# Order of the rotary products against the squaring pass in the q/k preparation loop

A Trainium2 kernel in raw Bass, reviewed for correctness before it was run.

## The reference

~~~python
import numpy as np
import jax
import jax.numpy as jnp
def _softmax(x, axis=-1):
    return jax.nn.softmax(x, axis=axis)
def _gelu(x):
    return jax.nn.gelu(x, approximate=True)
def _silu(x):
    return jax.nn.silu(x)
def _sigmoid(x):
    return jax.nn.sigmoid(x)
def _layernorm(x, axis=-1, eps=1e-05):
    m = jnp.mean(x, axis=axis, keepdims=True)
    v = jnp.var(x, axis=axis, keepdims=True)
    return (x - m) / jnp.sqrt(v + eps)
def _scatter_add(tgt, idx, src, axis=0):
    return tgt.at[idx].add(src)
def _segment_sum(src, seg, n):
    return jax.ops.segment_sum(src, seg, n)
kernel_name = 'mk_seq_postln_d1_jaxref_r8_45a0e1'
def setup_inputs(seed: int=0):
    np.random.seed(seed)
    _w = jnp.asarray
    def _L0_attn_setup():
        import jax, jax.numpy as jnp
        import numpy as np
        DIM = 128
        NUM_HEADS = 16
        HEAD_DIM = DIM // NUM_HEADS
        EPS = 1e-06
        def _apply_rope(q, k):
            B, N, H, D = q.shape
            half = D // 2
            freqs = 1.0 / 1250 ** (jnp.arange(0, half, dtype=jnp.float32) / half)
            t = jnp.arange(N, dtype=jnp.float32)
            freqs = jnp.outer(t, freqs)
            emb = jnp.concatenate([freqs, freqs], axis=-1)
            cos = jnp.cos(emb)[None, :, None, :]
            sin = jnp.sin(emb)[None, :, None, :]
            def rot(x):
                x1, x2 = (x[..., :half], x[..., half:])
                return jnp.concatenate([-x2, x1], axis=-1)
            return (q * cos + rot(q) * sin, k * cos + rot(k) * sin)
        def _rmsnorm(x, scale):
            var = jnp.mean(jnp.square(x.astype(jnp.float32)), axis=-1, keepdims=True)
            return (x * jax.lax.rsqrt(var + EPS) * scale).astype(x.dtype)
        key = jax.random.key(seed)
        ks = jax.random.split(key, 6)
        B, N = (4, 256)
        x = jax.random.normal(ks[0], (B, N, DIM), dtype=jnp.float32)
        lim_qkv = float(np.sqrt(6.0 / (DIM + 3 * DIM)))
        w_qkv = jax.random.uniform(ks[1], (DIM, 3 * DIM), jnp.float32, -lim_qkv, lim_qkv)
        q_scale = jnp.ones((HEAD_DIM,), jnp.float32)
        k_scale = jnp.ones((HEAD_DIM,), jnp.float32)
        lim_p = float(np.sqrt(6.0 / (DIM + DIM)))
        w_proj = jax.random.uniform(ks[2], (DIM, DIM), jnp.float32, -lim_p, lim_p)
        b_proj = jnp.zeros((DIM,), jnp.float32)
        return {'x': x, 'w_qkv': w_qkv, 'q_scale': q_scale, 'k_scale': k_scale, 'w_proj': w_proj, 'b_proj': b_proj}
    _L0_attn_in = _L0_attn_setup()
    def _L0_ffn_setup():
        import jax, jax.numpy as jnp
        import numpy as np
        D_IN, D_HID = (128, 512)
        def _ternary(key, shape):
            return jax.random.randint(key, shape, -1, 2).astype(jnp.float32)
        def _tlin(x, w, s):
            return jnp.einsum('bsi,oi->bso', x, w) * s
        key = jax.random.key(seed)
        ks = jax.random.split(key, 12)
        inv = lambda fan: 1.0 / np.sqrt(fan).astype(np.float32)
        return {'x': jax.random.normal(ks[0], (4, 256, D_IN), dtype=jnp.float32), 'w1_w': _ternary(ks[1], (D_HID, D_IN)), 'w1_s': jax.random.uniform(ks[2], (D_HID,), dtype=jnp.float32) * inv(D_IN), 'w2_w': _ternary(ks[3], (D_HID, D_IN)), 'w2_s': jax.random.uniform(ks[4], (D_HID,), dtype=jnp.float32) * inv(D_IN), 'h1_w': _ternary(ks[5], (D_HID, D_HID)), 'h1_s': jax.random.uniform(ks[6], (D_HID,), dtype=jnp.float32) * inv(D_HID), 'h2_w': _ternary(ks[7], (D_HID, D_HID)), 'h2_s': jax.random.uniform(ks[8], (D_HID,), dtype=jnp.float32) * inv(D_HID), 'w3_w': _ternary(ks[9], (D_IN, D_HID)), 'w3_s': jax.random.uniform(ks[10], (D_IN,), dtype=jnp.float32) * inv(D_HID)}
    _L0_ffn_in = _L0_ffn_setup()
    _d = {'L0_attn_x': _L0_attn_in['x'], 'L0_attn_w_qkv': _L0_attn_in['w_qkv'], 'L0_attn_q_scale': _L0_attn_in['q_scale'], 'L0_attn_k_scale': _L0_attn_in['k_scale'], 'L0_attn_w_proj': _L0_attn_in['w_proj'], 'L0_attn_b_proj': _L0_attn_in['b_proj'], 'L0_ffn_w1_w': _L0_ffn_in['w1_w'], 'L0_ffn_w1_s': _L0_ffn_in['w1_s'], 'L0_ffn_w2_w': _L0_ffn_in['w2_w'], 'L0_ffn_w2_s': _L0_ffn_in['w2_s'], 'L0_ffn_h1_w': _L0_ffn_in['h1_w'], 'L0_ffn_h1_s': _L0_ffn_in['h1_s'], 'L0_ffn_h2_w': _L0_ffn_in['h2_w'], 'L0_ffn_h2_s': _L0_ffn_in['h2_s'], 'L0_ffn_w3_w': _L0_ffn_in['w3_w'], 'L0_ffn_w3_s': _L0_ffn_in['w3_s']}
    _x0 = _d['L0_attn_x']
    _d['L0_attn_x'] = jax.random.normal(jax.random.fold_in(jax.random.key(seed), 1), (2, 1024, 128), dtype=_x0.dtype)
    del _x0
    return _d
def reference(L0_attn_x, L0_attn_w_qkv, L0_attn_q_scale, L0_attn_k_scale, L0_attn_w_proj, L0_attn_b_proj, L0_ffn_w1_w, L0_ffn_w1_s, L0_ffn_w2_w, L0_ffn_w2_s, L0_ffn_h1_w, L0_ffn_h1_s, L0_ffn_h2_w, L0_ffn_h2_s, L0_ffn_w3_w, L0_ffn_w3_s):
    def _L0_attn_ref(x, w_qkv, q_scale, k_scale, w_proj, b_proj):
        import jax, jax.numpy as jnp
        import numpy as np
        DIM = 128
        NUM_HEADS = 16
        HEAD_DIM = DIM // NUM_HEADS
        EPS = 1e-06
        def _apply_rope(q, k):
            B, N, H, D = q.shape
            half = D // 2
            freqs = 1.0 / 1250 ** (jnp.arange(0, half, dtype=jnp.float32) / half)
            t = jnp.arange(N, dtype=jnp.float32)
            freqs = jnp.outer(t, freqs)
            emb = jnp.concatenate([freqs, freqs], axis=-1)
            cos = jnp.cos(emb)[None, :, None, :]
            sin = jnp.sin(emb)[None, :, None, :]
            def rot(x):
                x1, x2 = (x[..., :half], x[..., half:])
                return jnp.concatenate([-x2, x1], axis=-1)
            return (q * cos + rot(q) * sin, k * cos + rot(k) * sin)
        def _rmsnorm(x, scale):
            var = jnp.mean(jnp.square(x.astype(jnp.float32)), axis=-1, keepdims=True)
            return (x * jax.lax.rsqrt(var + EPS) * scale).astype(x.dtype)
        B, N, C = x.shape
        qkv = jnp.einsum('bnc,cd->bnd', x, w_qkv).reshape(B, N, 3, NUM_HEADS, HEAD_DIM)
        q, k, v = (qkv[:, :, 0], qkv[:, :, 1], qkv[:, :, 2])
        q = _rmsnorm(q, q_scale)
        k = _rmsnorm(k, k_scale)
        q, k = _apply_rope(q, k)
        q = q.astype(jnp.float32) * HEAD_DIM ** (-0.5)
        k = k.astype(jnp.float32)
        v = v.astype(jnp.float32)
        logits = jnp.einsum('bqhd,bkhd->bhqk', q, k)
        attn = jax.nn.softmax(logits, axis=-1)
        out = jnp.einsum('bhqk,bkhd->bqhd', attn, v).reshape(B, N, C)
        return jnp.einsum('bnc,cd->bnd', out, w_proj) + b_proj
    def _L0_ffn_ref(x, w1_w, w1_s, w2_w, w2_s, h1_w, h1_s, h2_w, h2_s, w3_w, w3_s):
        import jax, jax.numpy as jnp
        import numpy as np
        D_IN, D_HID = (128, 512)
        def _ternary(key, shape):
            return jax.random.randint(key, shape, -1, 2).astype(jnp.float32)
        def _tlin(x, w, s):
            return jnp.einsum('bsi,oi->bso', x, w) * s
        h = jax.nn.silu(_tlin(x, w1_w, w1_s)) * _tlin(x, w2_w, w2_s)
        h = jax.nn.gelu(_tlin(h, h1_w, h1_s), approximate=False)
        h = jax.nn.gelu(_tlin(h, h2_w, h2_s), approximate=False)
        return _tlin(h, w3_w, w3_s)
    x = L0_attn_x
    x = _layernorm(x + _L0_attn_ref(x, L0_attn_w_qkv, L0_attn_q_scale, L0_attn_k_scale, L0_attn_w_proj, L0_attn_b_proj), axis=-1)
    x = _layernorm(x + _L0_ffn_ref(x, L0_ffn_w1_w, L0_ffn_w1_s, L0_ffn_w2_w, L0_ffn_w2_s, L0_ffn_h1_w, L0_ffn_h1_s, L0_ffn_h2_w, L0_ffn_h2_s, L0_ffn_w3_w, L0_ffn_w3_s), axis=-1)
    return x
_drawn_inputs = setup_inputs
def setup_inputs(seed=0):
    import zlib
    import numpy as np
    out = dict(_drawn_inputs(seed))
    spreads = {'L0_attn_q_scale': (1.0, 0.6), 'L0_attn_k_scale': (1.0, 0.6), 'L0_attn_b_proj': (0.0, 0.1)}
    factors = {'L0_ffn_w1_w': 8.0,
     'L0_ffn_w1_s': 8.0,
     'L0_ffn_w2_w': 8.0,
     'L0_ffn_w2_s': 8.0,
     'L0_ffn_h1_w': 8.0,
     'L0_ffn_h1_s': 8.0,
     'L0_ffn_h2_w': 8.0,
     'L0_ffn_h2_s': 8.0,
     'L0_ffn_w3_w': 8.0,
     'L0_ffn_w3_s': 8.0}
    for name, (base, spread) in spreads.items():
        noise = np.random.default_rng([zlib.crc32(name.encode()), seed]).standard_normal(out[name].shape)
        drawn = base * np.exp(spread * noise) if base else spread * noise
        out[name] = jnp.asarray(drawn.astype(out[name].dtype))
    for name, factor in factors.items():
        out[name] = (out[name] * factor).astype(out[name].dtype)
    return out
~~~

## The kernel before

This version failed with a data race:

~~~text
PsumBankConflict: PSUM bank conflict (core 0): DVE READ(ps) and the earlier Activation READ(ps) both use PSUM bank 0, partitions 0-31, and nothing orders them: the earlier instruction is Activation instruction #1 and engine DVE is only synchronized with Activation instructions through #0. Two engines may not access one 2048-byte PSUM bank within the same 32-partition quadrant at the same time, reads included and whether or not their bytes overlap (here partitions 0-127 on Activation and 0-127 on DVE): the bank is one single-ported RAM per partition and the hardware does not arbitrate. On trn2 the NEFF runs to completion and NRT reports TRAINIUM_NC_ERROR_TYPE_PSUM_COLLISION (NRT_EXEC_COMPLETED_WITH_ERR, code 1004), a colliding read can return corrupted data and a colliding Activation or DVE write is mostly dropped; measured for every pairing of a PE write, an Activation read or write and a DVE read or write in one block, clean across quadrants and across banks. Order the two with a semaphore wait, or put them on different banks. (neuron-cc's scheduler fences such pairs, in a pass concourse does not run; Tile serializes the accesses to each PSUM bank.)
Prior Instruction I-2833 : ACT Activation wait:S[qk_proj]>=1 out=[dt.float32@probs_set:[[8192, 128], [1, 1024]]] in=[dt.float32@ps_set:[[4096, 128], [1, 1024]], 0, 1, 0] func=ActivationFunctionType.Square  update:S[sq_done]++1
[cut]
~~~

~~~python
from contextlib import ExitStack
import numpy as np
import concourse.bass as bass
from concourse import mybir
F32 = mybir.dt.float32
F32R = mybir.dt.float32r
BF16 = mybir.dt.bfloat16
I32 = mybir.dt.int32
ALU = mybir.AluOpType
ACT = mybir.ActivationFunctionType
AX = mybir.AxisListType
P = 128
BATCH, SEQ, DIM = 2, 1024, 128
HEADS, HD = 16, 8
TOK = BATCH * SEQ
HID = 512
CH = 512
NCH = TOK // CH
TILES = CH // P
HG = 4
NG = HEADS // HG
KT = SEQ // P
STEPS = NG * KT
PARTS = 3
MROW = PARTS * PARTS * HD
KROWS = 96
HM = HID // P
VW = HD + 1
EPS_RMS, EPS_LN = 1e-6, 1e-5
LOGIT_BOUND = 60.0
MIX_FIRST = 4
MIX_CHUNK = 26
CHAIN_CHUNK = 13
C_S1, C_S2, C_H1, C_H2, C_W3 = 0, 4, 8, 12, 16
C_Q, C_QS, C_K, C_KS = 17, 18, 19, 20
NCOL = 21
def wait(eng, sem, count):
    if isinstance(count, int) and count <= 0:
        return
    eng.wait_ge(sem, count)
def build(nc, x_t, x_n, w_qkv, cols, scale_rows, bias, w_proj, w1, w2, h1, h2, w3, cosines, sines, means, eye, out):
    ctx = ExitStack()
    with ctx:
        def sb(name, shape, dt):
            return ctx.enter_context(nc.sbuf_tensor(name, shape, dt))
        def sem(name):
            return ctx.enter_context(nc.semaphore(name))
        q_scr = nc.dram_tensor("q_scr", [HEADS, 5 * HD, TOK], BF16).ap()
        k_scr = nc.dram_tensor("k_scr", [HEADS, 3 * HD, TOK], BF16).ap()
        m_scr = nc.dram_tensor("m_scr", [PARTS, HEADS, TOK], BF16).ap()
        xT = sb("xT", [P, TOK], F32)
        xb = sb("xb", [P, NCH * TILES, P], F32)
        wq = sb("wq", [P, 5 * P], F32)
        col = sb("col", [P, NCOL], F32)
        rope = sb("rope", [P, 4 * CH], F32)
        cosT, sinT = rope[:, 0:SEQ], rope[:, SEQ:2 * SEQ]
        attnT, yT = rope[:, 0:CH], rope[:, CH:2 * CH]
        x1, yo = (rope[:, i * CH:(i + 1) * CH].rearrange("p (t c) -> p t c", t=TILES) for i in (2, 3))
        mean8 = sb("mean8", [P, P], F32)
        ident = sb("ident", [P, P], F32)
        bias_b = sb("bias_b", [P, P], F32)
        wp = sb("wp", [P, P], F32)
        srow = sb("srow", [1, 2 * HD], F32)
        flags = sb("flags", [1, 4], F32)
        flags_i = sb("flags_i", [1, 2], I32)
        eps_c = sb("eps_c", [P, 1], F32)
        ones_c = sb("ones_c", [P, 1], F32)
        mhalf = sb("mhalf", [P, TILES], F32)
        zero16 = sb("zero16", [PARTS * HEADS, CH], BF16)
        ka = sb("ka", [KROWS, 2, HG, SEQ], BF16)
        qa = sb("qa", [KROWS, 2, HG, CH], BF16)
        va = sb("va", [P, 2, KT, HG, VW], F32)
        v_all = sb("v_all", [P, BATCH, NG, KT, HG, VW], F32)
        probs = sb("probs", [P, 4, HG, CH], F32)
        parts = sb("parts", [P, 2, PARTS, 2 * CH], BF16)
        oT = sb("oT", [P, 2, CH], F32)
        rden = sb("rden", [P, TILES, HG], F32)
        attn = sb("attn", [P, TILES, P], F32)
        r1 = sb("r1", [P, TILES, P], F32)
        stats = sb("stats", [P, TILES, 6], F32)
        mv = sb("mv", [P, TILES, 2], F32)
        ve = sb("ve", [P, TILES], F32)
        rs = sb("rs", [P, TILES], F32)
        NW = 2 * HID + 2 * HM * HID + HM * P
        W1, W2, H1, H2, W3 = 0, HID, 2 * HID, 2 * HID + HM * HID, 2 * HID + 2 * HM * HID
        ffn = sb("ffn", [P, 3 * HM * CH], F32)
        w_raw = ffn[:, 0:NW]
        pre_a = ffn[:, 0:HM * CH]
        pre_b = ffn[:, HM * CH:2 * HM * CH]
        act_o = ffn[:, 2 * HM * CH:3 * HM * CH]
        w_hi = sb("w_hi", [P, NW], F32R)
        w_lo = sb("w_lo", [P, NW], F32R)
        x_hi = sb("x_hi", [P, CH], F32R)
        x_lo = sb("x_lo", [P, CH], F32R)
        g_hi = sb("g_hi", [P, HM, CH], F32R)
        g_lo = sb("g_lo", [P, HM, CH], F32R)
        prep = probs[:].rearrange("p a h q -> p (a h q)")
        W2K = 2 * CH
        sq, lnv, rinv, rot_a, rot_b, hn, res = (prep[:, i * W2K:(i + 1) * W2K] for i in range(7))
        ps = ctx.enter_context(nc.psum_tensor("ps", [P, 8, CH], F32))
        S_BANK, O_BANK, MIX_BANK = 0, 4, 6
        in_w = sem("in_w")
        in_x = [sem(f"in_x{t}") for t in range(NCH)]
        in_rope = sem("in_rope")
        in_small = sem("in_small")
        in_res = sem("in_res")
        in_ffn = sem("in_ffn")
        zeros_set = sem("zeros_set")
        consts = sem("consts")
        v_ones = sem("v_ones")
        rows_set = sem("rows_set")
        shift_zero = sem("shift_zero")
        qk_proj = sem("qk_proj")
        v_proj = sem("v_proj")
        sq_done = sem("sq_done")
        var_ready = sem("var_ready")
        ln_done = sem("ln_done")
        rinv_done = sem("rinv_done")
        rot_done = sem("rot_done")
        h_done = sem("h_done")
        p1_done = sem("p1_done")
        res_done = sem("res_done")
        p2_done = sem("p2_done")
        p3_done = sem("p3_done")
        v_evac = sem("v_evac")
        scr_out = [sem("scr_out0"), sem("scr_out1")]
        aug_in = [sem("aug_in0"), sem("aug_in1")]
        qk_ready = sem("qk_ready")
        exp_done = sem("exp_done")
        pv_done = sem("pv_done")
        o_ready = sem("o_ready")
        o_copied = sem("o_copied")
        mix_ready = sem("mix_ready")
        mix_free = sem("mix_free")
        attn_ready = sem("attn_ready")
        var1 = sem("var_eps_ready")
        rstd = sem("rstd_ready")
        x1_ready = sem("x1_ready")
        xs_ready = sem("x_split_ready")
        pre_ready = sem("pre_ready")
        act_done = sem("act_done")
        g_ready = sem("g_split_ready")
        yT_ready = sem("yT_ready")
        y_ready = sem("y_ready")
        stored = sem("stored")
        w_split = sem("w_split")
        lo_flag = sem("lo_flag")
        res_add = sem("res_add")
        chain = sem("chain")
        block = ctx.enter_context(nc.Block())
        def s_tile(u):
            return ps[:, S_BANK + 2 * (u % 2):S_BANK + 2 * (u % 2) + 2, :]
        @block.sync
        def _(sp):
            sp.dma_start(wq[:], w_qkv).then_inc(in_w, 16)
            for t in range(2):
                sp.dma_start(xT[:, t * CH:(t + 1) * CH], x_t[:, t * CH:(t + 1) * CH]).then_inc(in_x[t], 16)
            sp.dma_start(col[:], cols).then_inc(in_small, 16)
            sp.dma_start(mean8[:], means).then_inc(in_small, 16)
            sp.dma_start(cosT, cosines).then_inc(in_rope, 16)
            sp.dma_start(sinT, sines).then_inc(in_rope, 16)
            for t in range(2, NCH):
                sp.dma_start(xT[:, t * CH:(t + 1) * CH], x_t[:, t * CH:(t + 1) * CH]).then_inc(in_x[t], 16)
            sp.dma_start(ident[:], eye).then_inc(in_res, 16)
            sp.dma_start(bias_b[:], bias).then_inc(in_res, 16)
            sp.dma_start(wp[:], w_proj).then_inc(in_res, 16)
            sp.dma_start(xb[:], x_n.rearrange("(t p) c -> p t c", p=P)).then_inc(in_res, 16)
            sp.wait_ge(zeros_set, 1)
            for c in range(NCH):
                sp.dma_start(m_scr.rearrange("a h t -> (a h) t")[:, c * CH:(c + 1) * CH], zero16[:]).then_inc(shift_zero, 16)
            def store_parts(t):
                sp.wait_ge(p3_done, t + 1)
                for i in range(5):
                    sp.dma_start(q_scr[:, i * HD:(i + 1) * HD, t * CH:(t + 1) * CH],
                                 parts[:, t % 2, i % PARTS, 0:CH]).then_inc(scr_out[t % 2], 16)
                for i in range(PARTS):
                    sp.dma_start(k_scr[:, i * HD:(i + 1) * HD, t * CH:(t + 1) * CH],
                                 parts[:, t % 2, i, CH:2 * CH]).then_inc(scr_out[t % 2], 16)
            def load_group(c, g, first=False):
                slot = g % 2
                if not first:
                    sp.wait_ge(pv_done, (4 * c + g - 1) * KT)
                b = c // 2
                for s in range(PARTS):
                    sp.dma_start(ka[24 * s:24 * s + 24, slot],
                                 k_scr[HG * g:HG * g + HG, :, bass.ds(b * SEQ, SEQ)].rearrange("h r t -> r h t")).then_inc(aug_in[slot], 16)
                    sp.dma_start(qa[24 * s:24 * s + 24, slot],
                                 q_scr[HG * g:HG * g + HG, HD * s:HD * s + 24, bass.ds(c * CH, CH)].rearrange("h r t -> r h t")).then_inc(aug_in[slot], 16)
                sp.dma_start(qa[MROW:MROW + PARTS, slot],
                             m_scr[:, HG * g:HG * g + HG, bass.ds(c * CH, CH)]).then_inc(aug_in[slot], 16)
                vw = KT * HG * VW
                sp.dma_start(va[:, slot].rearrange("p k h v -> p (k h v)"),
                             v_all[:].rearrange("p b g k h v -> p (b g k h v)")[:, bass.ds(b * NG * vw + g * vw, vw)]).then_inc(aug_in[slot], 16)
            store_parts(0)
            store_parts(1)
            sp.wait_ge(v_ones, 1)
            sp.wait_ge(rows_set, 1)
            sp.wait_ge(shift_zero, 16 * NCH)
            sp.wait_ge(v_evac, 2)
            sp.wait_ge(scr_out[0], 128)
            sp.wait_ge(scr_out[1], 128)
            load_group(0, 0, True)
            load_group(0, 1, True)
            store_parts(2)
            store_parts(3)
            for src, at in ((w1, W1), (w2, W2), (w3, W3)):
                if at == W3:
                    sp.dma_start(w_raw[:, at:at + HM * P].rearrange("p (k o) -> p k o", k=HM),
                                 src.rearrange("(k p) o -> p k o", p=P)).then_inc(in_ffn, 16)
                else:
                    sp.dma_start(w_raw[:, at:at + HID], src).then_inc(in_ffn, 16)
            for src, at in ((h1, H1), (h2, H2)):
                sp.dma_start(w_raw[:, at:at + HM * HID].rearrange("p (k o) -> p k o", k=HM),
                             src.rearrange("(k p) o -> p k o", p=P)).then_inc(in_ffn, 16)
            load_group(0, 2)
            load_group(0, 3)
            sp.wait_ge(v_evac, 4)
            sp.wait_ge(scr_out[0], 256)
            sp.wait_ge(scr_out[1], 256)
            with sp.Fori(1, NCH) as c:
                for g in range(NG):
                    load_group(c, g)
        @block.gpsimd
        def _(pool):
            pool.memset(zero16[:], 0.0).then_inc(zeros_set, 1)
            pool.memset(mhalf[:], -0.5)
            pool.memset(va[:], 1.0)
            pool.memset(v_all[:], 1.0).then_inc(v_ones, 1)
            pool.wait_ge(in_res, 64)
            pool.tensor_tensor(xb[:], xb[:], bias_b[:, None, :].to_broadcast([P, NCH * TILES, P]), ALU.add).then_inc(res_add, 1)
            def rsqrt(n):
                pool.wait_ge(var1, n + 1)
                pool.tensor_tensor(rs[:], ve[:], mhalf[:], ALU.pow).then_inc(rstd, 1)
            def finish(c):
                rsqrt(2 * c)
                rsqrt(2 * c + 1)
                pool.wait_ge(y_ready, c + 1)
                pool.dma_start(out.rearrange("(t p) c -> p t c", p=P)[:, bass.ds(c * TILES, TILES), :], yo).then_inc(stored, 16)
            with pool.Fori(0, NCH) as c:
                finish(c)
            pool.wait_ge(stored, 16 * NCH)
        @block.tensor
        def _(pe):
            def prepare(t):
                pe.wait_ge(in_x[t], 16)
                wait(pe, rot_done, t)
                wait(pe, sq_done, t)
                for i in range(4):
                    mm = pe.matmul(ps[:, i, :], wq[:, i * P:(i + 1) * P], xT[:, t * CH:(t + 1) * CH], start=True, stop=True)
                mm.then_inc(qk_proj, 1)
                wait(pe, v_evac, t - 1)
                for i in range(TILES):
                    mm = pe.matmul(ps[:, 6 + t % 2, i * P:(i + 1) * P], xT[:, t * CH + i * P:t * CH + (i + 1) * P],
                                   wq[:, 4 * P:5 * P], start=True, stop=True)
                mm.then_inc(v_proj, 1)
                pe.wait_ge(sq_done, t + 1)
                wait(pe, ln_done, t)
                for i in range(2):
                    mm = pe.matmul(ps[:, 4 + i, :], mean8[:], sq[:, i * CH:(i + 1) * CH], start=True, stop=True)
                mm.then_inc(var_ready, 1)
            def logits(c, step, pair):
                g, kt = divmod(step, KT)
                slot = g % 2
                if kt == 0 and pair == 0:
                    pe.wait_ge(aug_in[slot], 128 * (2 * c + g // 2 + 1))
                u = 2 * step + pair
                wait(pe, exp_done, 64 * c + u - 1)
                for i in range(2):
                    h = 2 * pair + i
                    mm = pe.matmul(s_tile(u)[:, i, :], ka[:, slot, h, kt * P:(kt + 1) * P], qa[:, slot, h, :], start=True, stop=True)
                mm.then_inc(qk_ready, 1)
            def values(c, step):
                g, kt = divmod(step, KT)
                pe.wait_ge(exp_done, 64 * c + 2 * step + 2)
                if kt == 0:
                    wait(pe, o_copied, 4 * c + g - 1)
                for h in range(HG):
                    mm = pe.matmul(ps[32 * h:32 * h + VW, O_BANK + g % 2, :], va[:, g % 2, kt, h, :], probs[:, step % 4, h, :],
                                   start=(kt == 0), stop=(kt == KT - 1))
                mm.then_inc(pv_done, 1)
                if kt == KT - 1:
                    pe.nop().then_inc(o_ready, 1)
            use = [0, 0]
            def mix(base):
                n = use[1]
                use[1] += 1
                wait(pe, mix_free, base + n - 1)
                return ps[:, MIX_BANK + (n + use[0]) % 2, :]
            def o_transpose(base, c, g):
                bank = mix(base)
                pe.wait_ge(o_copied, 4 * c + g + 1)
                for i in range(TILES):
                    mm = pe.transpose(bank[:, i * P:(i + 1) * P], oT[:, g % 2, i * P:(i + 1) * P], ident[:])
                mm.then_inc(mix_ready, 1)
            def project(base, c, stage):
                if stage < 2:
                    bank = mix(base)
                    pe.wait_ge(attn_ready, 4 * c + 4)
                    for i in range(2):
                        mm = pe.transpose(bank[:, i * P:(i + 1) * P], attn[:, 2 * stage + i, :], ident[:])
                else:
                    pe.wait_ge(mix_free, base + use[1])
                    bank = mix(base)
                    for i in range(TILES):
                        mm = pe.matmul(bank[:, i * P:(i + 1) * P], attnT[:, i * P:(i + 1) * P], wp[:], start=True, stop=True)
                mm.then_inc(mix_ready, 1)
            def x_transpose(base, c):
                bank = mix(base)
                pe.wait_ge(x1_ready, c + 1)
                for i in range(TILES):
                    mm = pe.transpose(bank[:, i * P:(i + 1) * P], x1[:, i, :], ident[:])
                mm.then_inc(mix_ready, 1)
            def split_products(bank, terms, passes):
                todo = [(w, x) for w_hl, x_hl in terms for w in w_hl[:1 + (passes > 2)] for x in x_hl]
                for i, (w, x) in enumerate(todo):
                    mm = pe.matmul(bank, w, x, start=(i == 0), stop=(i == len(todo) - 1))
                mm.then_inc(mix_ready, 1)
            def w_at(col0):
                return w_hi[:, col0:col0 + P], w_lo[:, col0:col0 + P]
            def up(base, c, m, passes):
                for w in (W1, W2):
                    bank = mix(base)
                    pe.wait_ge(xs_ready, c + 1)
                    split_products(bank, [(w_at(w + m * P), (x_hi[:], x_lo[:]))], passes)
            def hidden(base, c, layer, m, passes):
                bank = mix(base)
                pe.wait_ge(g_ready, 3 * c + 1 + layer)
                w = (H1, H2)[layer]
                split_products(bank, [(w_at(w + k * HID + m * P), (g_hi[:, k, :], g_lo[:, k, :])) for k in range(HM)], passes)
            def down(base, c, passes):
                bank = mix(base)
                pe.wait_ge(g_ready, 3 * c + 3)
                split_products(bank, [(w_at(W3 + k * P), (g_hi[:, k, :], g_lo[:, k, :])) for k in range(HM)], passes)
            def y_transpose(base, c):
                bank = mix(base)
                pe.wait_ge(yT_ready, c + 1)
                for i in range(TILES):
                    mm = pe.transpose(bank[:, i * P:(i + 1) * P], yT[:, i * P:(i + 1) * P], ident[:])
                mm.then_inc(mix_ready, 1)
            def ffn_at(base, c, step, passes):
                if step == 1:
                    o_transpose(base, c, NG - 1)
                if step == 2:
                    project(base, c, 0)
                    project(base, c, 1)
                if step == 3:
                    project(base, c, 2)
                if step == 6:
                    x_transpose(base, c)
                if 8 <= step < 12:
                    up(base, c, step - 8, passes)
                if 16 <= step < 20:
                    hidden(base, c, 0, step - 16, passes)
                if 23 <= step < 27:
                    hidden(base, c, 1, step - 23, passes)
                if step == 30:
                    down(base, c, passes)
                if step == 31:
                    y_transpose(base, c)
            def chunk(c, passes):
                base = 0 if passes == 0 else MIX_CHUNK * (c - 1) + MIX_FIRST
                use[0], use[1] = (0, 0) if passes == 0 else (MIX_FIRST, 0)
                for step in range(STEPS):
                    logits(c, step, 0)
                    logits(c, step, 1)
                    if step:
                        values(c, step - 1)
                    elif passes:
                        values(c - 1, STEPS - 1)
                    if passes:
                        ffn_at(base, c - 1, step, passes)
                    if step in (KT + 1, 2 * KT + 1, 3 * KT + 1):
                        o_transpose(base, c, step // KT - 1)
            def later_chunks(passes):
                with pe.Fori(1, NCH) as c:
                    chunk(c, passes)
                    assert use[1] == MIX_CHUNK
                base = MIX_CHUNK * (NCH - 1) + MIX_FIRST
                use[0], use[1] = MIX_FIRST, 0
                values(NCH - 1, STEPS - 1)
                for step in range(STEPS):
                    ffn_at(base, NCH - 1, step, passes)
            pe.wait_ge(in_w, 16)
            pe.wait_ge(in_small, 32)
            for t in range(NCH):
                prepare(t)
            pe.wait_ge(rot_done, NCH)
            pe.wait_ge(ln_done, NCH)
            pe.wait_ge(v_evac, NCH)
            pe.wait_ge(rows_set, 2)
            pe.wait_ge(in_res, 64)
            chunk(0, 0)
            bank = mix(0)
            pe.wait_ge(w_split, 1)
            pe.matmul(bank[0:1, 0:1], ve[:, 0:1], ones_c[:], start=True, stop=True).then_inc(mix_ready, 1)
            pe.wait_ge(lo_flag, 1)
            low = pe.value_load(flags_i[0:1, 1:2], min_val=0, max_val=1)
            with pe.If(low == 0):
                later_chunks(2)
            with pe.If(low == 1):
                later_chunks(4)
        @block.scalar
        def _(act):
            act.wait_ge(consts, 1)
            for t in range(NCH):
                act.wait_ge(qk_proj, t + 1)
                wait(act, var_ready, t)
                nc.scalar.activation(sq, ps[:, 0:2, :].rearrange("p a q -> p (a q)"), ACT.Square).then_inc(sq_done, 1)
                act.wait_ge(var_ready, t + 1)
                wait(act, rinv_done, t)
                nc.scalar.activation(lnv, ps[:, 4:6, :].rearrange("p a q -> p (a q)"), ACT.Ln, bias=eps_c[:]).then_inc(ln_done, 1)
                act.wait_ge(ln_done, t + 1)
                wait(act, h_done, t)
                nc.scalar.activation(rinv, lnv, ACT.Exp, scale=-0.5).then_inc(rinv_done, 1)
                act.wait_ge(h_done, t + 1)
                if t >= 2:
                    act.wait_ge(scr_out[t % 2], 128)
                nc.scalar.copy(parts[:, t % 2, 0, :], hn).then_inc(p1_done, 1)
                act.wait_ge(res_done, t + 1)
                nc.scalar.copy(parts[:, t % 2, 1, :], res).then_inc(p2_done, 1)
            act.wait_ge(p3_done, NCH)
            def exps(c, step):
                for pair in range(2):
                    u = 2 * step + pair
                    act.wait_ge(qk_ready, 64 * c + u + 1)
                    if pair == 0:
                        wait(act, pv_done, 32 * c + step - 3)
                    nc.scalar.activation(probs[:, step % 4, 2 * pair:2 * pair + 2, :], s_tile(u), ACT.Exp).then_inc(exp_done, 1)
            def activate(c, layer):
                act.wait_ge(pre_ready, 3 * c + layer + 1)
                nc.scalar.activation(act_o, pre_a, (ACT.Silu, ACT.Gelu, ACT.Gelu)[layer]).then_inc(act_done, 1)
            for step in range(STEPS):
                exps(0, step)
            with act.Fori(1, NCH) as c:
                for step in range(STEPS):
                    exps(c, step)
                    if step in (12, 20, 27):
                        activate(c - 1, (12, 20, 27).index(step))
            for layer in range(3):
                activate(NCH - 1, layer)
        @block.vector
        def _(dve):
            links = [0]
            def link(ins, base):
                links[0] += 1
                ins.then_inc(chain, 1)
                dve.wait_ge(chain, base + links[0])
            nc.vector.memset(eps_c[:], EPS_RMS)
            nc.vector.memset(ones_c[:], 1.0).then_inc(consts, 1)
            nc.vector.memset(ka[64:96], 1.0)
            nc.vector.memset(qa[64:96], 0.0).then_inc(rows_set, 1)
            dve.wait_ge(in_small, 32)
            link(nc.vector.tensor_scalar(col[:, C_Q:C_QS + 1], col[:, C_Q:C_QS + 1], HD ** -0.5, None, ALU.mult), 0)
            dve.wait_ge(in_rope, 32)
            for t in range(NCH):
                half = (t % 2) * CH
                dve.wait_ge(qk_proj, t + 1)
                for i, (c_, table, dst) in enumerate(((C_Q, cosT, rot_a), (C_K, cosT, rot_a), (C_QS, sinT, rot_b), (C_KS, sinT, rot_b))):
                    ins = nc.vector.scalar_tensor_tensor(
                        out=dst[:, (i % 2) * CH:(i % 2 + 1) * CH], in0=ps[:, i, :], scalar=col[:, c_:c_ + 1],
                        in1=table[:, half:half + CH], op0=ALU.mult, op1=ALU.mult)
                ins.then_inc(rot_done, 1)
                dve.wait_ge(rot_done, t + 1)
                link(nc.vector.tensor_tensor(rot_a, rot_a, rot_b, ALU.add), 0)
                dve.wait_ge(rinv_done, t + 1)
                wait(dve, p1_done, t)
                nc.vector.tensor_tensor(hn, rot_a, rinv, ALU.mult).then_inc(h_done, 1)
                dve.wait_ge(v_proj, t + 1)
                if t == 0:
                    dve.wait_ge(v_ones, 1)
                for i in range(TILES):
                    kt = (t % 2) * TILES + i
                    ins = nc.vector.tensor_copy(v_all[:, t // 2, :, kt, :, 0:HD],
                                                ps[:, 6 + t % 2, i * P:(i + 1) * P].rearrange("p (g h d) -> p g h d", g=NG, h=HG))
                ins.then_inc(v_evac, 1)
                dve.wait_ge(p1_done, t + 1)
                dve.wait_ge(h_done, t + 1)
                wait(dve, p3_done, t)
                nc.vector.tensor_tensor(res, hn, parts[:, t % 2, 0, :], ALU.subtract).then_inc(res_done, 1)
                dve.wait_ge(p2_done, t + 1)
                nc.vector.tensor_tensor(parts[:, t % 2, 2, :], res, parts[:, t % 2, 1, :], ALU.subtract).then_inc(p3_done, 1)
            dve.wait_ge(ln_done, NCH)
            nc.vector.memset(ps[:, O_BANK:O_BANK + 2, :], 0.0).then_inc(rows_set, 1)
            use = [0]
            def mixed(base):
                n = use[0]
                use[0] += 1
                dve.wait_ge(mix_ready, base + n + 1)
                return n
            def bank_of(n, first):
                return ps[:, MIX_BANK + (n + first) % 2, :]
            def copy_o(c, g):
                dve.wait_ge(o_ready, 4 * c + g + 1)
                nc.vector.tensor_copy(oT[:, g % 2, :], ps[:, O_BANK + g % 2, :]).then_inc(o_copied, 1)
            def normalise(base, cb, c, g, first):
                bank = bank_of(mixed(base), first).rearrange("p (t h r) -> p t h r", t=TILES, h=HG)
                link(nc.vector.reciprocal(rden[:], bank[:, :, :, HD]), cb)
                dst = attn[:, :, g * 32:(g + 1) * 32].rearrange("p t (h d) -> p t h d", h=HG)
                nc.vector.tensor_tensor(dst, bank[:, :, :, 0:HD], rden[:, :, :, None].to_broadcast([P, TILES, HG, HD]),
                                        ALU.mult).then_inc(attn_ready, 1)
                dve.nop().then_inc(mix_free, 1)
            def layer_norm(cb, src, dst):
                for i in range(TILES):
                    ins = nc.vector.bn_stats(stats[:, i, :], src[:, i, :])
                link(ins, cb)
                nc.vector.memset(ve[:], 0.0)
                for i in range(TILES):
                    ins = nc.vector.bn_aggr(mv[:, i, :], stats[:, i, :])
                link(ins, cb)
                nc.vector.tensor_scalar(ve[:], mv[:, :, 1], EPS_LN, None, ALU.add).then_inc(var1, 1)
            def scale_rows_of(n, src, dst):
                dve.wait_ge(rstd, n)
                for i in range(TILES):
                    ins = nc.vector.tensor_scalar(dst[:, i, :], src[:, i, :], mv[:, i, 0:1], rs[:, i:i + 1],
                                                  ALU.subtract, ALU.mult)
                return ins
            def split(cb, src, hi, lo):
                link(nc.vector.tensor_copy(hi, src), cb)
                return nc.vector.tensor_tensor(lo, src, hi.bitcast(F32), ALU.subtract)
            def ffn_at(base, cb, c, step, first):
                if step == 1:
                    normalise(base, cb, c, NG - 1, first)
                if step == 2:
                    for i in range(2):
                        n = mixed(base)
                        nc.vector.tensor_copy(attnT[:, i * 2 * P:(i + 1) * 2 * P], bank_of(n, first)[:, 0:2 * P]).then_inc(mix_free, 1)
                if step == 3:
                    n = mixed(base)
                    r = r1[:].rearrange("p t c -> p (t c)")
                    xr = xb[:].rearrange("p t c -> p (t c)")[:, bass.ds(c * CH, CH)]
                    nc.vector.tensor_tensor(r, bank_of(n, first), xr, ALU.add).then_inc(mix_free, 1)
                    dve.wait_ge(mix_free, base + n + 1)
                    layer_norm(cb, r1, x1)
                    scale_rows_of(2 * c + 1, r1, x1).then_inc(x1_ready, 1)
                if step == 6:
                    n = mixed(base)
                    split(cb, bank_of(n, first), x_hi[:], x_lo[:]).then_inc(mix_free, 1)
                    dve.nop().then_inc(xs_ready, 1)
                if 8 <= step < 12:
                    m = step - 8
                    for c0, dst in ((C_S1, pre_a), (C_S2, pre_b)):
                        n = mixed(base)
                        ins = nc.vector.tensor_scalar(dst[:, m * CH:(m + 1) * CH], bank_of(n, first), col[:, c0 + m:c0 + m + 1],
                                                      None, ALU.mult)
                        ins.then_inc(mix_free, 1)
                    if m == HM - 1:
                        dve.wait_ge(mix_free, base + n + 1)
                        dve.nop().then_inc(pre_ready, 1)
                for layer, s0 in ((0, 16), (1, 23)):
                    if s0 <= step < s0 + HM:
                        m = step - s0
                        n = mixed(base)
                        nc.vector.tensor_scalar(pre_a[:, m * CH:(m + 1) * CH], bank_of(n, first),
                                                col[:, (C_H1, C_H2)[layer] + m:(C_H1, C_H2)[layer] + m + 1],
                                                None, ALU.mult).then_inc(mix_free, 1)
                        if m == HM - 1:
                            dve.wait_ge(mix_free, base + n + 1)
                            dve.nop().then_inc(pre_ready, 1)
                gh, gl = g_hi[:].rearrange("p k q -> p (k q)"), g_lo[:].rearrange("p k q -> p (k q)")
                if step == 12:
                    dve.wait_ge(act_done, 3 * c + 1)
                    link(nc.vector.tensor_tensor(act_o, act_o, pre_b, ALU.mult), cb)
                    split(cb, act_o, gh, gl).then_inc(g_ready, 1)
                if step in (20, 27):
                    dve.wait_ge(act_done, 3 * c + 2 + (step == 27))
                    split(cb, act_o, gh, gl).then_inc(g_ready, 1)
                if step == 30:
                    n = mixed(base)
                    nc.vector.tensor_scalar(yT, bank_of(n, first), col[:, C_W3:C_W3 + 1], None, ALU.mult).then_inc(mix_free, 1)
                    dve.wait_ge(mix_free, base + n + 1)
                    dve.nop().then_inc(yT_ready, 1)
                if step == 31:
                    n = mixed(base)
                    nc.vector.tensor_tensor(r1[:].rearrange("p t c -> p (t c)"), bank_of(n, first),
                                            x1.rearrange("p t c -> p (t c)"), ALU.add).then_inc(mix_free, 1)
                    dve.wait_ge(mix_free, base + n + 1)
                    layer_norm(cb, r1, yo)
                    wait(dve, stored, 16 * c)
                    scale_rows_of(2 * c + 2, r1, yo).then_inc(y_ready, 1)
            def chunk(c, base, cb, first, with_ffn):
                for step in range(STEPS):
                    g, kt = divmod(step, KT)
                    if kt == 0 and g:
                        copy_o(c, g - 1)
                    if kt == 0 and g == 0 and with_ffn:
                        copy_o(c - 1, NG - 1)
                    if with_ffn:
                        ffn_at(base, cb, c - 1, step, first)
                    if kt == 1 and g:
                        normalise(base, cb, c, g - 1, first)
            dve.wait_ge(in_ffn, 80)
            link(nc.vector.tensor_copy(w_hi[:], w_raw), 0)
            link(nc.vector.tensor_tensor(w_lo[:], w_raw, w_hi[:].bitcast(F32), ALU.subtract), 0)
            nc.vector.tensor_reduce(ve[:, 0:1], w_lo[:].bitcast(F32), AX.X, ALU.max, apply_absolute_value=True).then_inc(w_split, 1)
            chunk(0, 0, 0, 0, False)
            n = mixed(0)
            link(nc.vector.tensor_scalar(flags[:, 0:1], bank_of(n, 0)[0:1, 0:1], 0.0, None, ALU.not_equal), 0)
            nc.vector.tensor_copy(flags_i[:, 1:2], flags[:, 0:1]).then_inc(lo_flag, 1)
            dve.nop().then_inc(mix_free, 1)
            dve.wait_ge(res_add, 1)
            start = links[0]
            with dve.Fori(1, NCH) as c:
                use[0], links[0] = 0, 0
                chunk(c, MIX_CHUNK * (c - 1) + MIX_FIRST, CHAIN_CHUNK * (c - 1) + start, MIX_FIRST, True)
                assert use[0] == MIX_CHUNK and links[0] == CHAIN_CHUNK
            use[0], links[0] = 0, 0
            copy_o(NCH - 1, NG - 1)
            for step in range(STEPS):
                ffn_at(MIX_CHUNK * (NCH - 1) + MIX_FIRST, CHAIN_CHUNK * (NCH - 1) + start, NCH - 1, step, MIX_FIRST)
def kernel(**inputs):
    import concourse.bacc as bacc
    from concourse.bass_utils import run_bass_kernel_spmd
    a = {k.split("_", 1)[1]: np.ascontiguousarray(v) for k, v in inputs.items()}
    x = a["attn_x"].reshape(TOK, DIM)
    swap = (np.arange(DIM) // HD) * HD + (np.arange(DIM) + HD // 2) % HD
    w = a["attn_w_qkv"]
    w_q, w_k, w_v = w[:, :DIM], w[:, DIM:2 * DIM], w[:, 2 * DIM:]
    d_of = np.arange(DIM) % HD
    q_s, k_s = a["attn_q_scale"][d_of], a["attn_k_scale"][d_of]
    by_tile = lambda s: s.reshape(HM, P).T
    half = HD // 2
    freqs = (np.float32(1.0) / np.float32(1250) ** (np.arange(half, dtype=np.float32) / np.float32(half))).astype(np.float32)
    angle = np.outer(np.arange(SEQ, dtype=np.float32), freqs).astype(np.float32)[:, d_of % half].T
    sign = np.where(d_of < half, -1.0, 1.0).astype(np.float32)[:, None]
    same_head = np.arange(P)[:, None] // HD == np.arange(P)[None, :] // HD
    arrays = {
        "x_t": x.T, "x_n": x,
        "w_qkv": np.concatenate([w_q, w_k, w_q[:, swap], w_k[:, swap], w_v], axis=1),
        "cols": np.concatenate([by_tile(a["ffn_w1_s"]), by_tile(a["ffn_w2_s"]), by_tile(a["ffn_h1_s"]), by_tile(a["ffn_h2_s"]),
                                a["ffn_w3_s"][:, None], q_s[:, None], q_s[swap][:, None], k_s[:, None], k_s[swap][:, None]], axis=1),
        "scale_rows": np.concatenate([a["attn_q_scale"], a["attn_k_scale"]])[None, :],
        "bias": np.broadcast_to(a["attn_b_proj"][None, :], (P, DIM)),
        "w_proj": a["attn_w_proj"],
        "w1": a["ffn_w1_w"].T, "w2": a["ffn_w2_w"].T, "h1": a["ffn_h1_w"].T, "h2": a["ffn_h2_w"].T, "w3": a["ffn_w3_w"].T,
        "cosines": np.cos(angle).astype(np.float32), "sines": (np.sin(angle) * sign).astype(np.float32),
        "means": (same_head / HD).astype(np.float32), "eye": np.eye(P, dtype=np.float32),
    }
    nc = bacc.Bacc("TRN2", target_bir_lowering=False, num_devices=1)
    sent, args = {}, []
    for name, v in arrays.items():
        v = np.ascontiguousarray(v)
        sent[f"in_{name}"] = v
        args.append(nc.dram_tensor(f"in_{name}", v.shape, mybir.dt.from_np(v.dtype), kind="ExternalInput").ap())
    out = nc.dram_tensor("out_y", (TOK, DIM), F32, kind="ExternalOutput").ap()
    build(nc, *args, out)
    r = run_bass_kernel_spmd(nc, [sent], core_ids=[0])
    return r.results[0]["out_y"].reshape(BATCH, SEQ, DIM)
~~~

## The change

The squaring pass on the Scalar engine and the rotary products on the Vector engine both read the projected q and k from PSUM banks 0 and 1. The change makes the Vector engine work first on the swapped copies in banks 2 and 3. It then waits for the squares of the same trip before it reads banks 0 and 1. The two engines still overlap, on different banks, and the results are unchanged.

~~~diff
--- before.py
+++ after.py
@@ -454,9 +454,11 @@
             dve.wait_ge(in_rope, 32)
             for t in range(NCH):
                 half = (t % 2) * CH
                 dve.wait_ge(qk_proj, t + 1)
-                for i, (c_, table, dst) in enumerate(((C_Q, cosT, rot_a), (C_K, cosT, rot_a), (C_QS, sinT, rot_b), (C_KS, sinT, rot_b))):
+                for i, c_, table, dst in ((2, C_QS, sinT, rot_b), (3, C_KS, sinT, rot_b), (0, C_Q, cosT, rot_a), (1, C_K, cosT, rot_a)):
+                    if i == 0:
+                        dve.wait_ge(sq_done, t + 1)
                     ins = nc.vector.scalar_tensor_tensor(
                         out=dst[:, (i % 2) * CH:(i % 2 + 1) * CH], in0=ps[:, i, :], scalar=col[:, c_:c_ + 1],
                         in1=table[:, half:half + CH], op0=ALU.mult, op1=ALU.mult)
                 ins.then_inc(rot_done, 1)
~~~

## The check

The check is the build for the chip, then a run in the instruction-level simulator with its race detector on. The run must end, and the outputs must be finite and agree with the reference within bounds. The ways it can end:

A. it passes
B. a data race: two accesses to the same memory (SBUF, PSUM or DRAM) that nothing orders, a PSUM bank conflict among them
C. a semaphore race: a wait that different increments can meet, or an increment or clear that is not ordered with a wait and can change what the wait sees
D. deadlock or hang: instructions wait on each other for ever, whether the build finds the cycle, the simulator stops, or the run times out
E. NaN or inf turns up in an output or on the way
F. wrong values: finite, but they differ from the reference by more than the check allows
G. a read of memory that was never written or still holds another tile's data, or an access out of bounds
H. the build refuses the kernel: no space, an operand or instruction that the hardware rules do not allow, or a check of the builder such as low-precision accumulation
I. the chip stops the program with an error

## The review, before the run

**Banks 0-3, the changed place.** PE writes all four and signals `qk_proj`. ACT squares `ps[:, 0:2, :]`. DVE now reads banks 2 and 3, passes `dve.wait_ge(sq_done, t + 1)`, then reads 0 and 1. Square t is the (t+1)th increment of `sq_done`, and only ACT raises it, so the wait names the right event. In the other direction, Square t+1 follows `qk_proj` t+2. PE reaches that only after `wait(pe, rot_done, t)` and `wait(pe, sq_done, t)` in its next trip, so the DVE reads of trip t are over. Banks 2 and 3 have no ACT access in this phase.

**Does the new wait close a cycle?** Square t needs `qk_proj` t+1 and `var_ready` t, plus ACT's earlier trips. Those trips need `h_done` and `res_done` up to t, which DVE gave in trip t-1. Nothing there depends on DVE's trip t. No cycle.

**Rotary values.** The tuple keeps each bank with its column and table: 2/C_QS/sin, 3/C_KS/sin, 0/C_Q/cos, 1/C_K/cos. `(i % 2) * CH` still puts q in the first half and k in the second. `rot_done` now sits on bank 1's product, which is the last of the four, and DVE waits for it before the add. The previous trip's read of `rot_a` ended at `h_done`; its read of `rot_b` ended at the `link`.

**Other banks in preparation.** Banks 4-5: PE waits `ln_done` t, and the DVE memset waits `ln_done` 4. Banks 6-7 alternate; PE at t waits `v_evac` t-1, which frees trip t-2. Before `chunk(0, 0)` PE waits `rot_done`, `ln_done`, `v_evac` and `rows_set`. Safe.

**Attention.** Logits u reuse the tile of u-2 and wait `64 * c + u - 1`: exact. A `probs` slot is reused after four steps behind `32 * c + step - 3`: exact. `probs` aliases the preparation scratch, and ACT passes `p3_done` 4 first. `load_group` gives eight DMAs, 128 per slot use, which matches PE's wait. `(4 * c + g - 1) * KT` frees the slot's previous group. O banks wait `4 * c + g - 1`, and the memset covers the rows that values never write.

**Mix banks.** Uses per chunk are 4 + 3 + 1 + 8 + 8 + 1 + 1 = 26. The first chunk has 3 plus the flag, 4. PE and DVE go through them in the same order, also at steps 9, 17 and 25. Chain links per chunk are 4 + 4 + 4 + 1 = 13, with 11 before the loop.

**Deadlock in the pipeline.** ACT at step 12 needs `pre_ready` from DVE step 11, fed by PE step 11. DVE step 12 then needs `act_done`, while PE needs `g_ready` only at step 16. Steps 20 and 27 have slack too: PE needs their `g_ready` only at steps 23 and 30.

**Memory and numerics.** SBUF comes to about 205 KiB per partition, and the earlier version already built. Rows 72-95 of `ka` and `qa` are ones against zeros. Three bf16 parts on both sides give all nine products. Logits stay far below the fp32 exp limit without a shift. Ternary weights times 8 split exactly, so the low part is zero and the two-pass path runs.

**Least trust: increments on nops.** `pe.nop().then_inc(o_ready, 1)`, the `mix_free` nop in `normalise` and the `xs_ready` nop follow an engine instruction with no wait on it. The Trainium skill's PSUM page says a nop's increment is not a completion signal on the chip. With `xs_ready`, the first `up` waits `mix_free` only through the use before `x_transpose`, so only the nop orders PE behind the write of `x_lo`. Other places, such as `yT_ready`, do wait first. If the detector gave a nop no credit for earlier instructions of its engine, `copy_o(0, 0)` would be reported. The earlier report counts synchronisation "through" an instruction number of the other engine, which suggests that a nop's increment covers what precedes it. That reading is an inference, and the earlier run stopped before any of these nops mattered.

No other unordered pair was found.

A 0.64, B 0.22, C 0.03, D 0.03, E 0.01, F 0.04, G 0.01, H 0.01, I 0.01

Forecast: A

## The result

The version failed with a data race.

~~~text
PsumBankConflict: PSUM bank conflict (core 0): DVE READ(ps) and the earlier PE WRITE(ps) both use PSUM bank 4, partitions 0-31, and nothing orders them: the earlier instruction is PE instruction #105 and engine DVE is only synchronized with PE instructions through #96. Two engines may not access one 2048-byte PSUM bank within the same 32-partition quadrant at the same time, reads included and whether or not their bytes overlap (here partitions 0-8 on PE and 0-127 on DVE): the bank is one single-ported RAM per partition and the hardware does not arbitrate. On trn2 the NEFF runs to completion and NRT reports TRAINIUM_NC_ERROR_TYPE_PSUM_COLLISION (NRT_EXEC_COMPLETED_WITH_ERR, code 1004), a colliding read can return corrupted data and a colliding Activation or DVE write is mostly dropped; measured for every pairing of a PE write, an Activation read or write and a DVE read or write in one block, clean across quadrants and across banks. Order the two with a semaphore wait, or put them on different banks. (neuron-cc's scheduler fences such pairs, in a pass concourse does not run; Tile serializes the accesses to each PSUM bank.)
Prior Instruction I-507 :  PE Matmult wait:S[exp_done]>=16 out=[dt.float32@ps_set+2048:[[4096, 9], [1, 512]]] in=[dt.float32@probs_set+6144:[[8192, 128], [1, 512]], dt.float32@va_set+252:[[576, 128], [1, 9]]] start_tensor_calc=False stop_tensor_calc=True tile_size=(128, 32) tile_position=(0, 0) 
Current Instruction I-3533 : DVE TensorCopy wait:S[o_ready]>=1 out=[dt.float32@oT_set:[[1024, 128], [1, 512]]] in=[dt.float32@ps_set+2048:[[4096, 128], [1, 512]]]  update:S[o_copied]++1
~~~

## The repair

A later version passed the same check. Against the failing version:

~~~diff
--- before.py
+++ after.py
@@ -128,7 +128,6 @@
         qk_ready = sem("qk_ready")
         exp_done = sem("exp_done")
         pv_done = sem("pv_done")
-        o_ready = sem("o_ready")
         o_copied = sem("o_copied")
         mix_ready = sem("mix_ready")
         mix_free = sem("mix_free")
@@ -278,8 +277,6 @@
                     mm = pe.matmul(ps[32 * h:32 * h + VW, O_BANK + g % 2, :], va[:, g % 2, kt, h, :], probs[:, step % 4, h, :],
                                    start=(kt == 0), stop=(kt == KT - 1))
                 mm.then_inc(pv_done, 1)
-                if kt == KT - 1:
-                    pe.nop().then_inc(o_ready, 1)
             use = [0, 0]
             def mix(base):
                 n = use[1]
@@ -492,15 +489,17 @@
             def bank_of(n, first):
                 return ps[:, MIX_BANK + (n + first) % 2, :]
             def copy_o(c, g):
-                dve.wait_ge(o_ready, 4 * c + g + 1)
+                dve.wait_ge(pv_done, KT * (4 * c + g + 1))
                 nc.vector.tensor_copy(oT[:, g % 2, :], ps[:, O_BANK + g % 2, :]).then_inc(o_copied, 1)
             def normalise(base, cb, c, g, first):
-                bank = bank_of(mixed(base), first).rearrange("p (t h r) -> p t h r", t=TILES, h=HG)
+                n = mixed(base)
+                bank = bank_of(n, first).rearrange("p (t h r) -> p t h r", t=TILES, h=HG)
                 link(nc.vector.reciprocal(rden[:], bank[:, :, :, HD]), cb)
                 dst = attn[:, :, g * 32:(g + 1) * 32].rearrange("p t (h d) -> p t h d", h=HG)
                 nc.vector.tensor_tensor(dst, bank[:, :, :, 0:HD], rden[:, :, :, None].to_broadcast([P, TILES, HG, HD]),
-                                        ALU.mult).then_inc(attn_ready, 1)
-                dve.nop().then_inc(mix_free, 1)
+                                        ALU.mult).then_inc(mix_free, 1)
+                dve.wait_ge(mix_free, base + n + 1)
+                dve.nop().then_inc(attn_ready, 1)
             def layer_norm(cb, src, dst):
                 for i in range(TILES):
                     ins = nc.vector.bn_stats(stats[:, i, :], src[:, i, :])
@@ -537,6 +536,7 @@
                 if step == 6:
                     n = mixed(base)
                     split(cb, bank_of(n, first), x_hi[:], x_lo[:]).then_inc(mix_free, 1)
+                    dve.wait_ge(mix_free, base + n + 1)
                     dve.nop().then_inc(xs_ready, 1)
                 if 8 <= step < 12:
                     m = step - 8
~~~

## Which parts matter

Each of these was run through the same check:

- only the part of the repair at lines 281 to 282 (from `if kt == KT - 1:`) of the failing version: deadlocked ("DeadlockException: Deadlock detected! / simulate(): machine quiescent with 44 timeline(s) still parked — deadlock: /   core 0 I-143: parked on SemWait { wait: SyncWait { sync_type: semaphore, id: 133, ant_name: Some("pv_done"), wait_mode: sem_ge_imm, wait_value: Some(16), wait_reg: None }, receive_overhead_ns: 0 }")
- only the part of the repair at lines 495 to 498 (from `dve.wait_ge(o_ready, 4 * c + g + 1)`) of the failing version: failed with a data race ("RaceCondition: Single-core race (core 0) / READ(x_lo) without proper synchronization with prior op WRITE(x_lo) which is DVE instruction #90, but this READ is only synchronized with DVE instructions through #89. / Prior Instruction I-3638 : DVE TensorTensor wait:S[chain]>=R[DVE_tmp_3635] out=[dt.float32r@x_lo_set:[[512, 128], [1, 512]]] in=[dt.float32@ps_set+3072:[[4096, 128], [1, 512]], dt.float32@x_hi_set:[[512, 128], [1, 512]]] op=AluOpType.subtract  update:S[mix_free]++1")
- only the part of the repair at lines 540 to 540 (from `dve.nop().then_inc(xs_ready, 1)`) of the failing version: failed with a data race, as before
- the repair without its part at lines 131 to 131 (from `o_ready = sem("o_ready")`) of the failing version: passed the check
- the repair without its part at lines 502 to 503 (from `ALU.mult).then_inc(attn_ready, 1)`) of the failing version: failed with a data race ("PsumBankConflict: PSUM bank conflict (core 0): PE WRITE(ps) and the earlier DVE READ(ps) both use PSUM bank 7, partitions 0-31, and nothing orders them: the earlier instruction is DVE instruction #97 and engine PE is only synchronized with DVE instructions through #96. Two engines may not access one 2048-byte PSUM bank within the same 32-partition quadrant at the same time, reads included and whether or not their bytes overlap (here partitions 0-127 on DVE and 0-127 on PE): the bank is one single-ported RAM per partition and the hardware does not arbitra")
- the repair without its part at lines 540 to 540 (from `dve.nop().then_inc(xs_ready, 1)`) of the failing version: failed with a data race ("RaceCondition: Single-core race (core 0) / READ(x_lo) without proper synchronization with prior op WRITE(x_lo) which is DVE instruction #90, but this READ is only synchronized with DVE instructions through #89. / Prior Instruction I-3629 : DVE TensorTensor wait:S[chain]>=R[DVE_tmp_3626] out=[dt.float32r@x_lo_set:[[512, 128], [1, 512]]] in=[dt.float32@ps_set+3072:[[4096, 128], [1, 512]], dt.float32@x_hi_set:[[512, 128], [1, 512]]] op=AluOpType.subtract  update:S[mix_free]++1")

## Why

**The fault.** The group's completion signal rides on a nop instead of on a matmul:

`mm.then_inc(pv_done, 1)`
`if kt == KT - 1:`
`pe.nop().then_inc(o_ready, 1)`

`copy_o` waits only for `dve.wait_ge(o_ready, 4 * c + g + 1)` before it reads the whole O bank. The nop follows the matmuls in PE's program but does not wait for them.

**How the message arises.** The reported PE operands decode as follows:
- `ps_set+2048` is bank 4.
- `probs_set+6144` is slot 3.
- `va_set+252` is kt 7 in slot 0 (7 × 36).

With output partitions 0-8 and `exp_done` >= 16, this is `values(0, 7)`, h = 0. The reader waits for `o_ready` >= 1, so it is `copy_o(0, 0)`.

The numbers agree when matmuls alone are counted from one:
- Preparation issues 40. Nine logits steps add 36 and seven values steps add 28, which makes 104. The first matmul of `values(0, 7)` is #105.
- #96 is the last matmul of `logits(0, 7, 1)` (40 + 32 + 24). It raises `qk_ready` to 16, ACT's exp follows, and that exp raises `exp_done` to 16, which PE waited for.

So the nop passed on what PE had already waited for, and none of the four matmuls just ahead of it.

**The reviewed change is not at fault.** `copy_o(0, 0)` comes after all preparation trips in DVE's program, and no conflict on banks 0-3 was reported. The nops were in the earlier version too; that run stopped before reaching them.

**What the repair does.** Three places had this defect, and the runs show them one behind another.

1. `dve.wait_ge(pv_done, KT * (4 * c + g + 1))` waits for the increment on the group's last matmul, which is the group's eighth `pv_done` increment. That part alone removes the bank 4 report; the run then fails on `x_lo`.
2. At step 6 the `xs_ready` nop follows the subtract that writes `x_lo`. By count the subtract is DVE #90, in trip c = 1. The `link` waited for #89, the copy to `x_hi`, which is where the report's "through #89" comes from. `dve.wait_ge(mix_free, base + n + 1)` ahead of the nop closes it. The repair without this line fails on `x_lo`.
3. In `normalise`, the `mix_free` nop follows the product that reads the bank. Counting on from #90 gives `copy_o` #91, four scalings to #95, the reciprocal #96 and the product #97. That is the step 9 `normalise` on bank 7 in the same trip. Moving `mix_free` onto the product, then waiting before the `attn_ready` nop, cures it. The repair without lines 502 to 503 reports #97 against #96.

These are real orderings: each wait is met by the instruction that finishes the work.

**What is only clean-up.** Dropping the `o_ready` declaration is irrelevant, since the repair without it passes. Removing the nop alone deadlocks. In code order, DVE's `copy_o(0, 0)` at step 8 comes before PE's `o_transpose(0, 0, 0)` at step 9. DVE waits for an `o_ready` that nothing raises, and PE waits for DVE's `o_copied`. By count `pv_done` then stops at 9, so the printed wait for 16 fits SP's `load_group(0, 3)`. Keeping the unused nop in the full repair should be harmless (not run); the run with the `copy_o` part alone kept it and got as far as `x_lo`.

**Not settled.** No run shows lines 502 to 503 alone. The numbering base is inferred from counts that agree.

## On a chip

It can do harm on a chip as well. The Trainium skill's page "PSUM — Partial Sum Buffer" describes this same sequence (matmul, nop that increments, VectorE copy) as unsafe, because the nop waits only for dispatch; the collision gives status 1004 and colliding reads can return wrong data. That rests on the page and the tool's text; no chip run of this kernel is shown.

## The review in hindsight

The review named the cause and chose another letter. It listed the `o_ready` nop, the `mix_free` nop in `normalise` and the `xs_ready` nop, which are the three places the repair changes. It even said that `copy_o(0, 0)` would be reported if a nop got no credit. It then gave B 0.22 and forecast A.

The step that went wrong is: "The earlier report counts synchronisation "through" an instruction number of the other engine, which suggests that a nop's increment covers what precedes it." The word "through" only says how far an established order reaches. No nop took part in that earlier report, so it was no evidence about nops. The review admitted that this was an inference and still let it outweigh the skill page it had just cited.

The code pointed the other way. For `pre_ready` and `yT_ready` the author placed `dve.wait_ge(mix_free, base + n + 1)` ahead of the nop; the three suspect places lack such a wait. For bank 4, no other wait in `copy_o` covers the last matmuls, so that doubt was never closed by a line.

The review's account of banks 0-3 and of the new `sq_done` wait held up in the run.

## What to carry to other kernels

Treat an increment on a nop as a signal only for the engine work that its engine has already waited for or drained, not for the engine instruction just before it. Put the increment on the last producing instruction, or wait for that instruction's own semaphore before the nop. After a fix that lets a run go further, list every nop that carries an increment and find the wait that covers it. A race detector that stops at its first finding hides the next ones, as happened with the three faults here.
